# Second x buffer for the Strassen operands, with the staging tiles, sum tiles and rank products rearranged around it

A Trainium2 kernel in raw Bass, reviewed for correctness before it was run.

## The reference

~~~python
import numpy as np
import jax
import jax.numpy as jnp
def _softmax(x, axis=-1):
    return jax.nn.softmax(x, axis=axis)
def _gelu(x):
    return jax.nn.gelu(x, approximate=True)
def _silu(x):
    return jax.nn.silu(x)
def _sigmoid(x):
    return jax.nn.sigmoid(x)
def _layernorm(x, axis=-1, eps=1e-05):
    m = jnp.mean(x, axis=axis, keepdims=True)
    v = jnp.var(x, axis=axis, keepdims=True)
    return (x - m) / jnp.sqrt(v + eps)
def _scatter_add(tgt, idx, src, axis=0):
    return tgt.at[idx].add(src)
def _segment_sum(src, seg, n):
    return jax.ops.segment_sum(src, seg, n)
kernel_name = 'mk_cond_resid_d2_seqx_r4_6747dd'
def setup_inputs(seed: int=0):
    np.random.seed(seed)
    _w = jnp.asarray
    def _rec_inputs():
        import jax
        import jax.numpy as jnp
        _rk = jax.random.key(seed)
        x = -0.000125 + 0.9999 * jax.random.normal(jax.random.fold_in(_rk, 1), (8, 256, 1024), jnp.float32)
        _lenS = 256 - jax.random.randint(jax.random.fold_in(_rk, 7), (8,), 0, max(1, 256 // 4) + 1, jnp.int32)
        _lenS2 = 256 - jax.random.randint(jax.random.fold_in(_rk, 8), (8,), 0, max(1, 256 // 4) + 1, jnp.int32)
        itok_B_0_23 = jax.random.randint(jax.random.fold_in(_rk, 11), (8,), 0, 24, jnp.int32)
        itok_B_6_15 = jax.random.randint(jax.random.fold_in(_rk, 12), (8,), 6, 16, jnp.int32)
        return (x, itok_B_0_23, itok_B_6_15)
    x, itok_B_0_23, itok_B_6_15 = _rec_inputs()
    def _L0_cond_setup():
        import jax, jax.numpy as jnp
        import numpy as np
        R = 16
        ALPHA = 32
        SCALING = ALPHA / R
        SLOTS = 32
        IN_F = 1024
        OUT_F = 1024
        B, T = (8, 256)
        key = jax.random.key(seed)
        k1, k2, k3, k4, k5, k6 = jax.random.split(key, 6)
        x = jax.random.normal(k1, (B, T, IN_F), dtype=jnp.float32)
        adapter_mapping = jax.random.randint(k2, (B,), 0, SLOTS, dtype=jnp.int32)
        W = jax.random.normal(k3, (OUT_F, IN_F), dtype=jnp.float32) * 0.02
        b = jax.random.normal(k4, (OUT_F,), dtype=jnp.float32) * 0.02
        lora_As = jax.random.normal(k5, (SLOTS, IN_F, R), dtype=jnp.float32) * 0.02
        lora_Bs = jax.random.normal(k6, (SLOTS, R, OUT_F), dtype=jnp.float32) * 0.02
        return {'x': x, 'adapter_mapping': adapter_mapping, 'W': W, 'b': b, 'lora_As': lora_As, 'lora_Bs': lora_Bs}
    _L0_cond_all = _L0_cond_setup()
    _L0_cond_in = {k: v for k, v in _L0_cond_all.items() if k in ('W', 'b', 'lora_As', 'lora_Bs')}
    del _L0_cond_all
    def _L1_cond_setup():
        import jax, jax.numpy as jnp
        import numpy as np
        B, S, D_IN, D_OUT = (4, 512, 1024, 1024)
        RANK, MAX_LORAS = (16, 32)
        key = jax.random.key(seed)
        ks = jax.random.split(key, 6)
        x = jax.random.normal(ks[0], (B, S, D_IN), dtype=jnp.float32)
        adapter_ids = jax.random.randint(ks[1], (B,), 0, MAX_LORAS)
        base_weight = jax.random.normal(ks[2], (D_OUT, D_IN), dtype=jnp.float32) * D_IN ** (-0.5)
        base_bias = jax.random.normal(ks[3], (D_OUT,), dtype=jnp.float32) * 0.01
        lora_A_w = jax.random.normal(ks[4], (MAX_LORAS, RANK, D_IN), dtype=jnp.float32) * D_IN ** (-0.5)
        lora_B_w = jax.random.normal(ks[5], (MAX_LORAS, D_OUT, RANK), dtype=jnp.float32) * RANK ** (-0.5)
        return {'x': x, 'adapter_ids': adapter_ids, 'base_weight': base_weight, 'base_bias': base_bias, 'lora_A_w': lora_A_w, 'lora_B_w': lora_B_w}
    _L1_cond_all = _L1_cond_setup()
    _L1_cond_in = {k: v for k, v in _L1_cond_all.items() if k in ('base_weight', 'base_bias', 'lora_A_w', 'lora_B_w')}
    del _L1_cond_all
    return {'x': x, 'itok_B_0_23': itok_B_0_23, 'itok_B_6_15': itok_B_6_15, 'L0_cond_W': _L0_cond_in['W'], 'L0_cond_b': _L0_cond_in['b'], 'L0_cond_lora_As': _L0_cond_in['lora_As'], 'L0_cond_lora_Bs': _L0_cond_in['lora_Bs'], 'L1_cond_base_weight': _L1_cond_in['base_weight'], 'L1_cond_base_bias': _L1_cond_in['base_bias'], 'L1_cond_lora_A_w': _L1_cond_in['lora_A_w'], 'L1_cond_lora_B_w': _L1_cond_in['lora_B_w']}
def reference(x, itok_B_0_23, itok_B_6_15, L0_cond_W, L0_cond_b, L0_cond_lora_As, L0_cond_lora_Bs, L1_cond_base_weight, L1_cond_base_bias, L1_cond_lora_A_w, L1_cond_lora_B_w):
    import jax
    import jax.numpy as jnp
    def _L0_cond_ref(x, adapter_mapping, W, b, lora_As, lora_Bs):
        import jax, jax.numpy as jnp
        import numpy as np
        R = 16
        ALPHA = 32
        SCALING = ALPHA / R
        SLOTS = 32
        IN_F = 1024
        OUT_F = 1024
        B, T = (8, 256)
        base_out = jnp.einsum('bti,oi->bto', x, W) + b
        A = lora_As[adapter_mapping]
        Bm = lora_Bs[adapter_mapping]
        lora_h = jnp.einsum('bti,bir->btr', x, A)
        lora_out = jnp.einsum('btr,bro->bto', lora_h, Bm)
        return base_out + lora_out * SCALING
    def _L1_cond_ref(x, adapter_ids, base_weight, base_bias, lora_A_w, lora_B_w):
        import jax, jax.numpy as jnp
        import numpy as np
        B, S, D_IN, D_OUT = (4, 512, 1024, 1024)
        RANK, MAX_LORAS = (16, 32)
        result = jnp.einsum('bsd,od->bso', x, base_weight) + base_bias
        A = lora_A_w[adapter_ids]
        Bw = lora_B_w[adapter_ids]
        h = jnp.einsum('bsd,brd->bsr', x, A)
        lora_out = jnp.einsum('bsr,bor->bso', h, Bw)
        result = result + lora_out
        return result.astype(x.dtype)
    x = x + _L0_cond_ref(x, itok_B_0_23, L0_cond_W, L0_cond_b, L0_cond_lora_As, L0_cond_lora_Bs)
    x = x + _L1_cond_ref(x, itok_B_6_15, L1_cond_base_weight, L1_cond_base_bias, L1_cond_lora_A_w, L1_cond_lora_B_w)
    return x
_drawn_inputs = setup_inputs
def setup_inputs(seed=0):
    import zlib
    import numpy as np
    out = dict(_drawn_inputs(seed))
    spreads = {}
    factors = {'L0_cond_b': 4.125, 'L1_cond_base_bias': 8.0}
    for name, (base, spread) in spreads.items():
        noise = np.random.default_rng([zlib.crc32(name.encode()), seed]).standard_normal(out[name].shape)
        drawn = base * np.exp(spread * noise) if base else spread * noise
        out[name] = jnp.asarray(drawn.astype(out[name].dtype))
    for name, factor in factors.items():
        out[name] = (out[name] * factor).astype(out[name].dtype)
    return out
~~~

## The kernel before

This version passed the check below.

Parts that the change does not touch are left out, as marked.

~~~python
from contextlib import ExitStack
import concourse.bass as bass
from concourse import mybir
F32 = mybir.dt.float32
F32R = mybir.dt.float32r
I32 = mybir.dt.int32
ALU = mybir.AluOpType
P = 128
HALF = 512
WARM = 8
DMA = 16
KH = 4
GROUP = 2
UNIT = {"u12": 0, "u11": 1, "v21": 2, "v22": 3, "v11": 4, "u21": 5, "u22": 6, "v12": 8,
        "us4": 0, "us3": 1, "us2": 1, "vt2": 4, "us1": 5, "vt3": 8, "vt1": 8, "vt4": 2,
        "m1": 7, "d11": 9, "t2": 0, "t3": 1, "t1": 2, "t4": 1}
SLOT = {"u11": 0, "v11": 1, "u12": 2, "v21": 3, "us3": 4, "vt3": 5, "us4": 0, "v22": 2, "us2": 4, "vt2": 0,
        "us1": 1, "u22": 3, "vt1": 5, "vt4": 2, "d11": 0, "t3": 4, "t2": 5, "d21": 1, "t1": 3, "t4": 2, "d22": 6}
REST = ("12", "21", "22")
PARTS = {"u11": KH, "v11": KH, "u12": 2, "v21": 2, "d21": KH, "d22": KH}
A11, A21, A12, A22, S1, S2, S3, S4 = range(8)
B11, B21, B22, T1, T2, T3, T4 = range(7)
def lora_pair(nc, xT, U11, V11, W0, W1T, A0, B0T, A1T, B1, b0, b1, idx0, idx1, out):
    B, _, _, QW = xT.shape
    TILES = 4
    CT = P // TILES
    assert U11.shape[0] == W0.shape[1] * GROUP == KH
    KT = 2 * KH
    D = KT * P
    QUAD = KH * HALF
    T = 2 * P
    NH = D // W0.shape[4]
    RK = A0.shape[-1]
    SLOTS = A0.shape[0]
    BR = B * RK
    assert BR == P and 2 * RK == CT and NH == 2 and QW == KH * P == HALF
    STACK = 6 * RK + 2
    ORDER_M7 = (1, 2, 3, 0)
    ORDER_M6 = (2, 3, 0, 1)
    ORDER_LAST = (3, 1, 2, 0)
    with ExitStack() as ctx:
        def sb(name, shape, dt):
            return ctx.enter_context(nc.sbuf_tensor(name, shape, dt))
        def sem(name):
            return ctx.enter_context(nc.semaphore(name))
# ... lines 46 to 50 left out
        with nc.sbuf_tensor("raw_a", [P, 4, QUAD], F32) as raw_a:
            pass
        b1_hl = sb("b1_hl", [P, 2, D], F32R)
        sb("raw_a_rest", [P, 3, QUAD], F32)
        with nc.sbuf_tensor("raw_b", [P, 6, QUAD], F32) as raw_b:
            pass
        late = sb("late", [P, 6, QUAD], F32R)
        a1 = sb("a1", [P, KT, 2 * BR], F32R)
        b0w = sb("b0w", [P, KT, 2 * BR + 32], F32R)
        t_cols = sb("t_cols", [2 * RK, B], F32)
        t_sum = sb("t_sum", [P, 1], F32)
        with nc.sbuf_tensor("factor_sums", [P, 2, HALF], F32) as factor_sums:
            pass
        aa = sb("aa", [P, 2 * HALF], F32)[:, 0:HALF].rearrange("p (s k c) -> p s k c", s=2, k=KT)
        c_rows = sb("c_rows", [P, D], F32R)
        rows = sb("rows", [P, 4, HALF], F32)
        g_all = sb("g_all", [P, KT, BR], F32)
        a0_raw = sb("a0_raw", [P, 2, KT * RK], F32)
        scratch = sb("scratch", [P, 2 * BR + 2], F32)
        s_hl = sb("s_hl", [P, 2, BR], F32R)
        h_sum = sb("h_sum", [2 * RK, T], F32)
        ident = sb("ident", [P, P], F32)
        same_batch = sb("same_batch", [P, B, RK], F32)
        rb_dram = nc.dram_tensor("rb_rows", (B, STACK, D), F32, kind="Internal").ap()
        t_dram = nc.dram_tensor("t_sums", (BR, 1), F32, kind="Internal").ap()
        bias_sum = rows[:, 0:2, :].rearrange("p a n -> p (a n)")
        b1_raw = rows[:, 2:4, :].rearrange("p a n -> p (a n)")
        a1_raw = g_all[:, :, :].rearrange("p k n -> p (k n)")
# ... lines 79 to 88 left out
        CW = HALF
        c_hl = [c_rows[0:NH * CT, part * CW:(part + 1) * CW] for part in range(2)]
        gt_raw = g_all[:, KH:KT, :].rearrange("p k n -> p (k n)")
        def raw(name):
            at = UNIT[name]
            return raw_a[:, at, :] if at < 4 else raw_b[:, at - 4, :]
        def raw_k(name, k, n=1):
            return raw(name)[:, k * HALF:(k + n) * HALF]
        def op(name, part):
            return ops[:, SLOT[name], part, :]
        def op_k(name, part, k, n=1):
            return op(name, part)[:, k * HALF:(k + n) * HALF]
        def d22(part, k):
            return late[:, 4 + part, k * HALF:(k + 1) * HALF]
        def t_op(t, part, k):
            if t == B22:
                return d22(part, k)
            return op_k({B11: "d11", B21: "d21", T1: "t1", T2: "t2", T3: "t3", T4: "t4"}[t], part, k)
        xr = raw("v22").rearrange("p (j n) -> p j n", j=4)
        def x_op(j, part):
            return late[:, part if j <= A22 else 2 + part, (j % 4) * HALF:(j % 4 + 1) * HALF]
        stage_q = raw_a[:, 0:3, :].rearrange("p s (k n) -> p (s k) n", n=HALF)
        p1_c = [rows[:, 2, :], stage_q[:, 4, :]]
        c11 = [rows[:, 3, :], stage_q[:, 5, :]]
        u2 = [stage_q[:, 0, :], stage_q[:, 6, :]]
        u3 = [stage_q[:, 1, :], stage_q[:, 7, :]]
        u4 = [stage_q[:, 2, :], stage_q[:, 8, :]]
        c21, c22, c12 = u2, u3, u4
        def s_raw(j, b):
            if b == 0 and j in (S3, S4):
                return rows[:, 2 if j == S3 else 3, :]
            return {S1: rows[:, 0, :], S2: rows[:, 1, :], S3: stage_q[:, 9, :], S4: stage_q[:, 10, :]}[j]
        def x_raw(j, b):
            return xr[:, j, :] if j <= A22 else s_raw(j, b)
        banks = [ctx.enter_context(nc.psum_tensor(f"bank{i}", [P, HALF], F32)) for i in range(8)]
        a_banks, b_banks = banks[0:KH], banks[KH:2 * KH]
        LAST = (banks[0], banks[1])
        X, Z, Y, V, W = (banks[i] for i in (4, 5, 3, 2, 0))
        warm_set = sem("warm_set")
        landed = {q: sem(f"landed_{q}") for q in ("u12", "u21", "u22", "v12", "v21", "v22")}
        first_landed = {q: [sem(f"landed_{q}_{g}") for g in range(KH)] for q in ("u11", "v11")}
        lora_landed = sem("lora_landed")
        b0t_landed = sem("b0t_landed")
        b1_landed = sem("b1_landed")
        idx_landed = sem("idx_landed")
        b0_landed = sem("b0_landed")
        bias1_landed = sem("bias1_landed")
        x_landed = [sem(f"x_landed{j}") for j in range(4)]
        a0_landed = [sem(f"a0_landed{s}") for s in range(2)]
        r_bounced = sem("r_bounced")
        b1_bounced = sem("b1_bounced")
        bounced = sem("bounced")
        rb_landed = [sem(f"rb_landed{s}") for s in range(2)]
        stored = {q: sem(f"stored_{q}") for q in ("c11", "c12", "c21", "c22")}
        last_stored = [sem(f"last_stored{n}") for n in range(2)]
        ident_made = sem("ident_made")
        masks_made = sem("masks_made")
# ... lines 146 to 203 left out
        LAST_USE = {A11: 1, A12: 2, S4: 3, A22: 4, S1: 5, S2: 6, S3: 7}
        def filled(q, n):
            ahead = list(SLOT)[:list(SLOT).index(q)]
            return n + sum(PARTS.get(p, 1) for p in ahead if SLOT[p] == SLOT[q])
        def words(v):
            return v.bitcast(F32)
        @block.sync
        def _(sp):
            def load_x(b):
                for j in (A11, A21, A12, A22):
                    if b >= 1:
                        if j != A21:
                            sp.wait_ge(op_lo[j], b)
                        for s in {A11: (S2, S3), A21: (S1, S3), A12: (S4,), A22: (S1,)}[j]:
                            sp.wait_ge(s_made[s], b)
                        sp.wait_ge(h_summed, b)
                    sp.dma_start(xr[:, j, :], xT[b, :, j, :]).then_inc(x_landed[j], DMA)
            def load_rb(b):
                if b >= 2:
                    sp.wait_ge(p_done[3], b - 1)
                    sp.wait_ge(p_done[4], b - 1)
                    sp.wait_ge(p_done[2], b - 1)
                    sp.wait_ge(z_full, b - 1)
                sp.dma_start(words(rb[b % 2]), rb_dram[b, :, :]).then_inc(rb_landed[b % 2], DMA)
            def store(b, q, h, name, tile):
                sp.wait_ge(made[name], b + 1)
                sp.dma_start(out[b * T + q * P:b * T + (q + 1) * P, h * HALF:(h + 1) * HALF], tile[b % 2]
                             ).then_inc(stored[name], DMA)
            for k in range(KH):
                for q, src in (("u11", U11), ("v11", V11)):
                    sp.dma_start(raw_k(q, k), src[k, :, :]).then_inc(first_landed[q][k], DMA)
            for q in ("u12", "v21", "u21", "v22", "v12", "u22"):
                src = W0 if q[0] == "u" else W1T
                sp.dma_start(raw(q).rearrange("p (g n) -> p g n", n=GROUP * HALF),
                             src[REST.index(q[1:]), :, :, :, :].rearrange("g p k n -> p g (k n)")
                             ).then_inc(landed[q], DMA)
# ... lines 240 to 247 left out
            def bounce(n, src, done):
                for g, part in enumerate((0, 1, 0)):
                    at = (2 * g + n) * RK
                    sp.dma_start(rb_dram[:, at:at + RK, :], words(src[:, part, :])).then_inc(done, DMA)
            sp.wait_ge(b1_split, 2)
            bounce(1, b1_hl, b1_bounced)
            sp.wait_ge(lo[SLOT["v22"]], filled("v22", 1))
            sp.wait_ge(summed["vt1"], 1)
            sp.wait_ge(bias_step, 2 * KT)
            load_x(0)
            sp.wait_ge(r_lo, NH)
            bounce(0, r_hl, r_bounced)
            sp.wait_ge(c_split, 2)
            for part in range(2):
                for j in range(NH):
                    sp.dma_start(rb_dram[:, 6 * RK + part, j * CW:(j + 1) * CW],
                                 words(c_hl[part][j * CT:j * CT + B, :])).then_inc(bounced, DMA)
            sp.wait_ge(r_bounced, 3 * DMA)
            sp.wait_ge(b1_bounced, 3 * DMA)
            sp.wait_ge(bounced, 2 * NH * DMA)
            sp.wait_ge(gt_summed, 2)
            for b in range(2):
                load_rb(b)
            for b in range(B):
                if b + 1 < B:
                    load_x(b + 1)
                if 2 <= b + 1 < B:
                    load_rb(b + 1)
                store(b, 0, 0, "c11", c11)
                store(b, 1, 0, "c21", c21)
                store(b, 1, 1, "c22", c22)
                if b + 1 < B:
                    store(b, 0, 1, "c12", c12)
            for n in range(2):
                at = n * HALF // 2
# ... lines 283 to 285 left out
            for q in ("c11", "c21", "c22"):
                sp.wait_ge(stored[q], B * DMA)
            sp.wait_ge(stored["c12"], (B - 1) * DMA)
            for n in range(2):
                sp.wait_ge(last_stored[n], DMA)
        @block.gpsimd
        def _(pool):
# ... lines 293 to 330 left out
            pool.wait_ge(masks_made, 3)
            pool.wait_ge(r_passed, NH)
            for s in range(2):
                if s:
# ... lines 335 to 339 left out
        def _(act):
# ... lines 341 to 347 left out
            def high(q):
                nc.scalar.copy(op(q, 0), raw(q)).then_inc(hi[SLOT[q]], 1)
            def high_factors(n):
                src, to, landed = ((a1_raw, a1, lora_landed), (b0t_raw, b0w, b0t_landed))[n]
                act.wait_ge(landed, B * DMA)
                nc.scalar.copy(to[:, :, 0:BR].rearrange("p k (b r) -> p b k r", b=B),
                               src.rearrange("p (b k r) -> p b k r", b=B, k=KT)).then_inc(lora_hi, 1)
                if n == 1:
                    act.wait_ge(b0_landed, DMA)
# ... lines 357 to 372 left out
                act.wait_ge(t3_kept, KH)
                if m == 0:
                    act.wait_ge(gt_copied, 2)
                nc.scalar.copy(b_banks[m][:, :], a_banks[m][:, :]).then_inc(e_put, 1)
            def high_r(h):
                act.wait_ge(r_summed, h + 1)
                nc.scalar.mul(r_hl[:, 0, h * HALF:(h + 1) * HALF], a_banks[h][:, :], 2.0).then_inc(r_hi, 1)
            def high_x(j, b):
                if j <= A22:
                    act.wait_ge(x_landed[j], (b + 1) * DMA)
                else:
                    act.wait_ge(s_made[j], b + 1)
                if b >= 1:
                    act.wait_ge(p_done[LAST_USE[j]], b)
                nc.scalar.copy(x_op(j, 0), x_raw(j, b)).then_inc(op_hi[j], 1)
            def keep_p1(b):
                act.wait_ge(p_done[1], b + 1)
                if b == 0:
                    act.wait_ge(op_lo[S3], 1)
                if b == 1:
                    act.wait_ge(lo[SLOT["t4"]], filled("t4", 1))
                if b >= 2:
                    act.wait_ge(kept["u2"], b - 1)
                    act.wait_ge(kept["u3"], b - 1)
                nc.scalar.copy(p1_c[b % 2], X[:, :]).then_inc(kept["p1"], 1)
            def put_c11(b):
                act.wait_ge(p_done[2], b + 1)
                if b == 0:
                    act.wait_ge(op_lo[S4], 1)
                if b >= 2:
                    act.wait_ge(stored["c11"], (b - 1) * DMA)
                nc.scalar.copy(c11[b % 2], X[:, :]).then_inc(made["c11"], 1)
            act.dma_start(idx[0:1, B:2 * B], idx1).then_inc(idx_landed, DMA)
            act.dma_start(idx[0:1, 0:B], idx0).then_inc(idx_landed, DMA)
            act.dma_start(b0_raw[:, :], b0).then_inc(b0_landed, DMA)
            for k in range(KH):
                high_first(k)
            high_half("u12", 0)
# ... lines 411 to 451 left out
            act.wait_ge(b1_landed, B * DMA)
            nc.scalar.copy(b1_hl[:, 0, :], b1_raw).then_inc(b1_split, 1)
            act.wait_ge(st_step, 2)
            nc.scalar.copy(s_hl[:, 0, :], s_t).then_inc(st_step, 1)
# ... lines 456 to 474 left out
            act.wait_ge(c_summed, 1)
            nc.scalar.copy(c_hl[0], b_banks[2][0:NH * CT, :]).then_inc(c_split, 1)
            act.wait_ge(c_split, 2)
            put_e(2)
# ... lines 479 to 502 left out
            for n in range(KH):
                high_d21(n)
            act.wait_ge(summed["t1"], KH)
            high("t1")
            keep_p1(0)
# ... lines 508 to 530 left out
        def _(dve):
# ... lines 532 to 538 left out
            def diagonal(k):
                for q in ("u11", "v11"):
# ... lines 541 to 543 left out
                    block_k = raw_k(q, k)[:, k * P:(k + 1) * P]
                    nc.vector.tensor_tensor(block_k, block_k, ident[:, :], ALU.add).then_inc(diag_added, 1)
            def low_first(k):
                for q in ("u11", "v11"):
# ... lines 548 to 554 left out
            def low(q):
                dve.wait_ge(hi[SLOT[q]], filled(q, 1))
                nc.vector.tensor_tensor(op(q, 1), raw(q), op(q, 0), ALU.subtract).then_inc(lo[SLOT[q]], 1)
            def combine(q, left, right, how):
                nc.vector.tensor_tensor(raw(q), raw(left), raw(right), how).then_inc(summed[q], 1)
            def low_factors(n):
                src, to = ((a1_raw, a1), (b0t_raw, b0w))[n]
                dve.wait_ge(lora_hi, n + 1)
                nc.vector.tensor_tensor(to[:, :, BR:2 * BR].rearrange("p k (b r) -> p b k r", b=B),
                                        src.rearrange("p (b k r) -> p b k r", b=B, k=KT),
                                        to[:, :, 0:BR].rearrange("p k (b r) -> p b k r", b=B),
                                        ALU.subtract).then_inc(lora_lo, 1)
                if n == 1:
                    dve.wait_ge(lora_hi, 3)
                    nc.vector.tensor_tensor(b0w[:, :, 2 * BR + 1], b0_raw[:, :], b0w[:, :, 2 * BR],
                                            ALU.subtract).then_inc(lora_lo, 1)
            def halves(v):
                v = v.rearrange("p (b k r) -> p b k r", b=B, k=KT)
# ... lines 573 to 601 left out
            def low_d22(n):
                m = ORDER_LAST[n]
                dve.wait_ge(hi[SLOT["d22"]], filled("d22", n + 1))
                nc.vector.tensor_tensor(d22(1, m), b_banks[m][:, :], d22(0, m), ALU.subtract).then_inc(lo[SLOT["d22"]], 1)
                nc.vector.tensor_tensor(raw_k("t1", m), b_banks[m][:, :], raw_k("t2", m), ALU.subtract
                                        ).then_inc(summed["t1"], 1)
            def low_d21(n):
                m = ORDER_LAST[n]
                dve.wait_ge(hi[SLOT["d21"]], filled("d21", n + 1))
                nc.vector.tensor_tensor(op_k("d21", 1, m), a_banks[m][:, :], op_k("d21", 0, m), ALU.subtract
                                        ).then_inc(lo[SLOT["d21"]], 1)
                nc.vector.tensor_tensor(raw_k("t4", m), a_banks[m][:, :], raw_k("t2", m), ALU.subtract
                                        ).then_inc(summed["t4"], 1)
            def low_x(j, b):
                dve.wait_ge(op_hi[j], b + 1)
                nc.vector.tensor_tensor(x_op(j, 1), x_raw(j, b), x_op(j, 0), ALU.subtract).then_inc(op_lo[j], 1)
            def sum_s1(b):
                dve.wait_ge(x_landed[A21], (b + 1) * DMA)
                dve.wait_ge(x_landed[A22], (b + 1) * DMA)
                if b >= 1:
                    dve.wait_ge(op_lo[S1], b)
                nc.vector.tensor_tensor(s_raw(S1, b), xr[:, A21, :], xr[:, A22, :], ALU.add).then_inc(s_made[S1], 1)
            def sum_s2(b):
                dve.wait_ge(x_landed[A11], (b + 1) * DMA)
                if b >= 1:
                    dve.wait_ge(op_lo[S2], b)
                dve.wait_ge(s_made[S1], b + 1)
                nc.vector.tensor_tensor(s_raw(S2, b), s_raw(S1, b), xr[:, A11, :], ALU.subtract).then_inc(s_made[S2], 1)
            def sum_s3(b):
                dve.wait_ge(x_landed[A11], (b + 1) * DMA)
                dve.wait_ge(x_landed[A21], (b + 1) * DMA)
                if b == 0:
                    dve.wait_ge(b1_split, 2)
                else:
                    if b == 1:
                        dve.wait_ge(lo[SLOT["t1"]], filled("t1", 1))
                    dve.wait_ge(op_lo[S3], b)
                nc.vector.tensor_tensor(s_raw(S3, b), xr[:, A11, :], xr[:, A21, :], ALU.subtract).then_inc(s_made[S3], 1)
            def sum_s4(b):
                dve.wait_ge(x_landed[A12], (b + 1) * DMA)
                if b == 0:
                    dve.wait_ge(b1_split, 2)
                else:
                    if b == 1:
                        dve.wait_ge(lo[SLOT["t1"]], filled("t1", 1))
                    dve.wait_ge(op_lo[S4], b)
                dve.wait_ge(s_made[S2], b + 1)
                nc.vector.tensor_tensor(s_raw(S4, b), xr[:, A12, :], s_raw(S2, b), ALU.subtract).then_inc(s_made[S4], 1)
            def factors(b):
                s = b % 2
                dve.wait_ge(a0_landed[s], (b // 2 + 1) * DMA)
                dve.wait_ge(g_made, NH)
                if b == 0:
                    dve.wait_ge(a_diff_lo, 1)
                if b >= 2:
                    dve.wait_ge(h_summed, b - 1)
                nc.vector.tensor_copy(aa[:, s, :, 0:RK], a0_raw[:, s, :].rearrange("p (k r) -> p k r", k=KT)
                                      ).then_inc(aa_ready, 1)
                nc.vector.tensor_copy(aa[:, s, :, RK:2 * RK], g_all[:, :, b * RK:(b + 1) * RK]).then_inc(aa_ready, 1)
            def stack_h(b):
                s = b % 2
                bank = banks[6 + s]
                dve.wait_ge(h_summed, b + 1)
                if b >= 1:
                    dve.wait_ge(h_added, b)
                nc.vector.tensor_copy(h_tmp, bank[CT:2 * CT, 0:T]).then_inc(h_moved, 1)
                for j in range(2, TILES):
                    dve.wait_ge(h_moved, b * (TILES - 1) + j - 1)
                    nc.vector.tensor_tensor(h_tmp, bank[j * CT:(j + 1) * CT, 0:T], h_tmp, ALU.add).then_inc(h_moved, 1)
                dve.wait_ge(h_moved, (b + 1) * (TILES - 1))
                if b == 0:
                    dve.wait_ge(t_landed, DMA)
                nc.vector.scalar_tensor_tensor(out=h_sum[:, :], in0=bank[0:CT, 0:T], scalar=t_cols[:, b:b + 1],
                                               in1=h_tmp, op0=ALU.add, op1=ALU.add).then_inc(h_added, 1)
                dve.wait_ge(h_added, b + 1)
                if b >= 2:
# ... lines 678 to 684 left out
                nc.vector.tensor_tensor(h_stack[s][4 * RK:6 * RK, :], h_sum[:, :], h_stack[s][0:2 * RK, :],
                                        ALU.subtract).then_inc(h_ready, 1)
            def make_u2(b):
                dve.wait_ge(p_done[6], b + 1)
# ... lines 689 to 692 left out
                if b >= 2:
                    dve.wait_ge(stored["c21"], (b - 1) * DMA)
                nc.vector.tensor_tensor(u2[b % 2], Y[:, :], p1_c[b % 2], ALU.add).then_inc(kept["u2"], 1)
            def make_u4(b):
                dve.wait_ge(p_done[5], b + 1)
                if b >= 2:
                    dve.wait_ge(stored["c12"], (b - 1) * DMA)
                dve.wait_ge(kept["u2"], b + 1)
                nc.vector.tensor_tensor(u4[b % 2], Z[:, :], u2[b % 2], ALU.add).then_inc(kept["u4"], 1)
            def make_u3(b):
                dve.wait_ge(p_done[7], b + 1)
                if b >= 2:
                    dve.wait_ge(stored["c22"], (b - 1) * DMA)
                nc.vector.tensor_tensor(u3[b % 2], Y[:, :], p1_c[b % 2], ALU.add).then_inc(kept["u3"], 1)
            def put_c21(b):
                dve.wait_ge(p_done[4], b + 1)
                dve.wait_ge(kept["u3"], b + 1)
                dve.wait_ge(kept["u4"], b + 1)
                nc.vector.tensor_tensor(c21[b % 2], V[:, :], u3[b % 2], ALU.add).then_inc(made["c21"], 1)
            def put_c22(b):
                dve.wait_ge(z_full, b + 1)
                dve.wait_ge(made["c21"], b + 1)
                nc.vector.tensor_tensor(c22[b % 2], Z[:, :], u3[b % 2], ALU.add).then_inc(made["c22"], 1)
            def put_c12_last():
                b = B - 1
                dve.wait_ge(kept["u4"], b + 1)
                for n in range(2):
                    cols = slice(n * HALF // 2, (n + 1) * HALF // 2)
# ... lines 721 to 723 left out
            def put_c12(b):
                dve.wait_ge(p_done[3], b + 1)
                dve.wait_ge(kept["u4"], b + 1)
                nc.vector.tensor_tensor(c12[b % 2], W[:, :], u4[b % 2], ALU.add).then_inc(made["c12"], 1)
            nc.vector.memset(c_rows[:, 0:HALF].bitcast(F32), 0.0).then_inc(warm_set, 1)
            nc.vector.memset(bias_sum, 0.0).then_inc(bias_zeroed, 1)
# ... lines 730 to 756 left out
            dve.wait_ge(b0_landed, DMA)
            nc.vector.tensor_tensor(b0_sum[:, :], b0_raw[:, 0:KH], b0_raw[:, KH:KT], ALU.add).then_inc(b0_summed, 1)
            dve.wait_ge(bias1_landed, DMA)
            dve.wait_ge(summed["vt3"], 1)
# ... lines 761 to 777 left out
            nc.vector.tensor_tensor(b_sums[:, :, BR:2 * BR].rearrange("p k (b r) -> p b k r", b=B),
                                    b_sum_raw.rearrange("p (b k r) -> p b k r", b=B, k=KH),
                                    b_sums[:, :, 0:BR].rearrange("p k (b r) -> p b k r", b=B), ALU.subtract
                                    ).then_inc(b_sum_lo, 1)
            bias_first(2)
            bias_first(3)
# ... lines 784 to 790 left out
            dve.wait_ge(masks_made, 3)
            nc.vector.tensor_tensor(s_t, scratch[:, 0:BR], scratch[:, BR:2 * BR], ALU.add).then_inc(st_step, 1)
            nc.vector.tensor_tensor(t_sum[:, :], scratch[:, 2 * BR:2 * BR + 1], scratch[:, 2 * BR + 1:2 * BR + 2],
                                    ALU.add).then_inc(t_summed, 1)
            dve.wait_ge(st_step, 1)
            nc.vector.tensor_tensor(s_t, s_t, same_batch[:, :, :].rearrange("p b r -> p (b r)"),
                                    ALU.mult).then_inc(st_step, 1)
            low("vt2")
            dve.wait_ge(st_step, 3)
            nc.vector.tensor_tensor(s_hl[:, 1, :], s_t, s_hl[:, 0, :], ALU.subtract).then_inc(st_step, 1)
            dve.wait_ge(b1_split, 1)
            nc.vector.tensor_tensor(b1_hl[:, 1, :], b1_raw, b1_hl[:, 0, :], ALU.subtract).then_inc(b1_split, 1)
            dve.wait_ge(summed["vt2"], 1)
            dve.wait_ge(lo[SLOT["vt3"]], filled("vt3", 1))
            combine("vt1", "v22", "vt2", ALU.subtract)
            dve.wait_ge(lo[SLOT["v21"]], filled("v21", 2))
            dve.wait_ge(bias_step, 2 * KT)
            combine("vt4", "v21", "vt2", ALU.subtract)
            low_r(0)
# ... lines 810 to 822 left out
            dve.wait_ge(d11_kept, KH)
            dve.wait_ge(r_summed, NH)
            dve.wait_ge(b1_bounced, 3 * DMA)
            combine("t2", "d11", "t3", ALU.add)
            dve.wait_ge(c_split, 1)
            nc.vector.tensor_tensor(c_hl[1], b_banks[2][0:NH * CT, :], c_hl[0], ALU.subtract).then_inc(c_split, 1)
            low("d11")
            sum_s1(0)
            sum_s2(0)
            low("t3")
            for j in (A11, A12, A22):
                low_x(j, 0)
            dve.wait_ge(lo[SLOT["vt4"]], filled("vt4", 1))
            dve.wait_ge(summed["t2"], 1)
            dve.wait_ge(lo[SLOT["d11"]], filled("d11", 1))
            low_d22(0)
            sum_s3(0)
            sum_s4(0)
            low_x(S1, 0)
            low_x(S2, 0)
            low_d22(1)
            low_x(S3, 0)
            low_x(S4, 0)
            low_d22(2)
            low_d22(3)
            low("t2")
            dve.wait_ge(lo[SLOT["t3"]], filled("t3", 1))
            low_d21(0)
            g_copy(1)
            factors(0)
            low_d21(1)
            factors(1)
            low_d21(2)
            low_d21(3)
            stack_h(0)
            low("t1")
            make_u2(0)
            low("t4")
            for j in (A11, A12):
                low_x(j, 1)
            make_u4(0)
            sum_s1(1)
            sum_s2(1)
            low_x(S2, 1)
            make_u3(0)
            put_c21(0)
            put_c22(0)
            low_x(S1, 1)
            low_x(A22, 1)
            sum_s3(1)
            sum_s4(1)
            put_c12(0)
            low_x(S3, 1)
            low_x(S4, 1)
            for b in range(1, B):
                if b >= 2:
                    low_x(S4, b)
                stack_h(b)
                if b + 1 < B:
                    factors(b + 1)
                    low_x(A11, b + 1)
                make_u2(b)
                if b + 1 < B:
                    sum_s1(b + 1)
                    sum_s2(b + 1)
                    low_x(S2, b + 1)
                    sum_s3(b + 1)
                    low_x(A12, b + 1)
                    sum_s4(b + 1)
                make_u4(b)
                if b + 1 < B:
                    low_x(S1, b + 1)
                make_u3(b)
                if b + 1 < B:
                    low_x(S3, b + 1)
                put_c21(b)
                put_c22(b)
                if b + 1 < B:
                    low_x(A22, b + 1)
                    put_c12(b)
                else:
                    put_c12_last()
        @block.tensor
        def _(pe):
# ... lines 907 to 984 left out
            pe.wait_ge(lo[SLOT["us4"]], filled("us4", 1))
            pe.wait_ge(lo[SLOT["v22"]], filled("v22", 1))
            for n, m in enumerate(ORDER_M7):
                pe.wait_ge(e1_made, n + 1)
                row_block("us4", "v22", b_banks[m], m, True).then_inc(m_done[3], 1)
            pe.wait_ge(lora_lo, 3)
            pe.wait_ge(d11_kept, 2)
# ... lines 992 to 997 left out
            r_passes(b0w[:, 0:KH, :], "v11", a_banks[0], True)
            r_passes(b0w[:, KH:KT, :], "v21", a_banks[0], False).then_inc(r_passed, 1)
            pe.wait_ge(st_copied, 1)
            r_passes(b0w[:, 0:KH, :], "vt3", a_banks[1], True)
            pe.wait_ge(b_sum_lo, 1)
            r_passes(b_sums, "v22", a_banks[1], False).then_inc(r_passed, 1)
            pe.wait_ge(st_step, 4)
            pe.wait_ge(b1_split, 2)
            for h in range(NH):
                cols = slice(h * HALF, (h + 1) * HALF)
# ... lines 1008 to 1015 left out
            pe.wait_ge(t3_kept, KH)
            pe.wait_ge(bias_step, 2 * KT)
            for j in range(NH):
                last = mm(b_banks[2][j * CT:(j + 1) * CT, :], ones_b[:, 0:CT], bias_sum[:, j * CW:(j + 1) * CW],
# ... lines 1020 to 1031 left out
            for n, m in enumerate(ORDER_LAST):
                row_block("u22", "vt4", a_banks[m], m, True).then_inc(m_done[4], 1)
                if n == 1:
                    pe.wait_ge(lo[SLOT["d22"]], filled("d22", 1))
                    pe.wait_ge(summed["t1"], 1)
                    turn(1, b_banks[3])
            def product(b, x, t, bank, start):
                pe.wait_ge(op_lo[x], b + 1)
                for k in range(KH):
                    tok = slice(k * P, (k + 1) * P)
# ... lines 1042 to 1047 left out
            def ranks(b, q, h, bank):
                return mm(bank[:, :], h_stack[b % 2][0:STACK, q * P:(q + 1) * P], rb[b % 2][:, h * HALF:(h + 1) * HALF],
                          start=False, stop=True, skip_group_check=True)
            def stacked(b):
                pe.wait_ge(h_ready, b + 1)
                pe.wait_ge(rb_landed[b % 2], (b // 2 + 1) * DMA)
                if b == 0:
                    pe.wait_ge(ones_set, 2)
            def h_product(b):
                s = b % 2
                pe.wait_ge(aa_ready, 2 * (b + 1))
                for j in (A11, A21, A12, A22):
                    pe.wait_ge(x_landed[j], (b + 1) * DMA)
                if b == 0:
                    pe.wait_ge(lo[SLOT["d22"]], filled("d22", KH))
                    pe.wait_ge(summed["t1"], KH)
                if b >= 2:
                    pe.wait_ge(h_added, b - 1)
                for k in range(KT):
                    kh, tok, j = k // KH, slice(k % KH * P, (k % KH + 1) * P), k % TILES
                    last = mm(banks[6 + s][j * CT:(j + 1) * CT, 0:T], aa[:, s, k, :],
                              xr[:, 2 * kh:2 * kh + 2, tok], start=(k < TILES), stop=(k >= KT - TILES))
                last.then_inc(h_summed, 1)
            def p1(b):
                if b == 0:
                    pe.wait_ge(lo[SLOT["d11"]], filled("d11", 1))
                    pe.wait_ge(lo[SLOT["d22"]], filled("d22", KH))
                    pe.wait_ge(summed["t1"], KH)
                else:
                    pe.wait_ge(made["c11"], b)
                product(b, A11, B11, X, True).then_inc(p_done[1], 1)
            def p2(b):
                if b == 0:
# ... lines 1081 to 1085 left out
            def p3_last():
                b = B - 1
                pe.wait_ge(made["c12"], b)
                pe.wait_ge(op_lo[S4], b + 1)
                for n in range(2):
                    cols = slice(n * HALF // 2, (n + 1) * HALF // 2)
# ... lines 1092 to 1116 left out
            def p5(b):
                if b == 0:
                    pe.wait_ge(lo[SLOT["t1"]], filled("t1", 1))
                else:
                    pe.wait_ge(made["c22"], b)
                product(b, S1, T1, Z, True).then_inc(p_done[5], 1)
            def fill_z(b):
                pe.wait_ge(kept["u4"], b + 1)
                ranks(b, 1, 1, Z).then_inc(z_full, 1)
            def p6(b):
# ... lines 1127 to 1130 left out
                else:
                    pe.wait_ge(kept["u3"], b)
                product(b, S2, T2, Y, True).then_inc(p_done[6], 1)
            def p7(b):
                if b == 0:
                    pe.wait_ge(lo[SLOT["t3"]], filled("t3", 1))
                pe.wait_ge(kept["u2"], b + 1)
                product(b, S3, T3, Y, False).then_inc(p_done[7], 1)
            h_product(0)
            for b in range(B):
                p1(b)
                p6(b)
                p2(b)
                p5(b)
                p7(b)
                if b + 1 < B:
                    h_product(b + 1)
                p4(b)
                fill_z(b)
                if b + 1 < B:
                    p3(b)
                else:
                    p3_last()
def kernel(x, itok_B_0_23, itok_B_6_15, L0_cond_W, L0_cond_b, L0_cond_lora_As, L0_cond_lora_Bs,
           L1_cond_base_weight, L1_cond_base_bias, L1_cond_lora_A_w, L1_cond_lora_B_w):
    import numpy as np
# ... lines 1157 to 1159 left out
    B, T, D = x.shape
# ... lines 1161 to 1191 left out
    for name, a in ins.items():
        a = np.ascontiguousarray(a)
        arrays[name] = a
        args.append(nc.dram_tensor(name, a.shape, mybir.dt.from_np(a.dtype), kind="ExternalInput").ap())
    out = nc.dram_tensor("out", (B * T, D), F32, kind="ExternalOutput").ap()
# ... lines 1197 to 1200 left out
~~~

## The change

The kernel now keeps two batches of x in SBUF, in the freed `v22` and `t1` units, so the loads run two batches ahead and arrive as two half-batch DMAs. To free `t1`, the staging area shrinks to two units, S3 moves into the unused half of the `aa` room, and S4 shares a row tile with S1. With x present early, the tensor engine runs the LoRA rank products of two batches back to back after every even batch, and the vector engine prepares their factors in pairs. Each store also waits for the previous store on its semaphore.

~~~diff
--- before.py
+++ after.py
@@ -60,9 +60,10 @@
         t_cols = sb("t_cols", [2 * RK, B], F32)
         t_sum = sb("t_sum", [P, 1], F32)
         with nc.sbuf_tensor("factor_sums", [P, 2, HALF], F32) as factor_sums:
             pass
-        aa = sb("aa", [P, 2 * HALF], F32)[:, 0:HALF].rearrange("p (s k c) -> p s k c", s=2, k=KT)
+        aa_room = sb("aa", [P, 2 * HALF], F32)
+        aa = aa_room[:, 0:HALF].rearrange("p (s k c) -> p s k c", s=2, k=KT)
         c_rows = sb("c_rows", [P, D], F32R)
         rows = sb("rows", [P, 4, HALF], F32)
         g_all = sb("g_all", [P, KT, BR], F32)
         a0_raw = sb("a0_raw", [P, 2, KT * RK], F32)
@@ -103,24 +104,21 @@
         def t_op(t, part, k):
             if t == B22:
                 return d22(part, k)
             return op_k({B11: "d11", B21: "d21", T1: "t1", T2: "t2", T3: "t3", T4: "t4"}[t], part, k)
-        xr = raw("v22").rearrange("p (j n) -> p j n", j=4)
+        xr = [raw(q).rearrange("p (j n) -> p j n", j=4) for q in ("v22", "t1")]
         def x_op(j, part):
             return late[:, part if j <= A22 else 2 + part, (j % 4) * HALF:(j % 4 + 1) * HALF]
-        stage_q = raw_a[:, 0:3, :].rearrange("p s (k n) -> p (s k) n", n=HALF)
+        stage_q = raw_a[:, 0:2, :].rearrange("p s (k n) -> p (s k) n", n=HALF)
         p1_c = [rows[:, 2, :], stage_q[:, 4, :]]
         c11 = [rows[:, 3, :], stage_q[:, 5, :]]
         u2 = [stage_q[:, 0, :], stage_q[:, 6, :]]
         u3 = [stage_q[:, 1, :], stage_q[:, 7, :]]
-        u4 = [stage_q[:, 2, :], stage_q[:, 8, :]]
+        u4 = [stage_q[:, 2, :], stage_q[:, 3, :]]
         c21, c22, c12 = u2, u3, u4
-        def s_raw(j, b):
-            if b == 0 and j in (S3, S4):
-                return rows[:, 2 if j == S3 else 3, :]
-            return {S1: rows[:, 0, :], S2: rows[:, 1, :], S3: stage_q[:, 9, :], S4: stage_q[:, 10, :]}[j]
+        s_raw = {S1: rows[:, 0, :], S2: rows[:, 1, :], S3: aa_room[:, HALF:2 * HALF], S4: rows[:, 0, :]}
         def x_raw(j, b):
-            return xr[:, j, :] if j <= A22 else s_raw(j, b)
+            return xr[b % 2][:, j, :] if j <= A22 else s_raw[j]
         banks = [ctx.enter_context(nc.psum_tensor(f"bank{i}", [P, HALF], F32)) for i in range(8)]
         a_banks, b_banks = banks[0:KH], banks[KH:2 * KH]
         LAST = (banks[0], banks[1])
         X, Z, Y, V, W = (banks[i] for i in (4, 5, 3, 2, 0))
@@ -132,9 +130,9 @@
         b1_landed = sem("b1_landed")
         idx_landed = sem("idx_landed")
         b0_landed = sem("b0_landed")
         bias1_landed = sem("bias1_landed")
-        x_landed = [sem(f"x_landed{j}") for j in range(4)]
+        x_landed = [[sem(f"x_landed{s}{h}") for h in range(NH)] for s in range(2)]
         a0_landed = [sem(f"a0_landed{s}") for s in range(2)]
         r_bounced = sem("r_bounced")
         b1_bounced = sem("b1_bounced")
         bounced = sem("bounced")
@@ -209,16 +207,19 @@
             return v.bitcast(F32)
         @block.sync
         def _(sp):
             def load_x(b):
-                for j in (A11, A21, A12, A22):
-                    if b >= 1:
-                        if j != A21:
-                            sp.wait_ge(op_lo[j], b)
-                        for s in {A11: (S2, S3), A21: (S1, S3), A12: (S4,), A22: (S1,)}[j]:
-                            sp.wait_ge(s_made[s], b)
-                        sp.wait_ge(h_summed, b)
-                    sp.dma_start(xr[:, j, :], xT[b, :, j, :]).then_inc(x_landed[j], DMA)
+                if b == 1:
+                    sp.wait_ge(lo[SLOT["t1"]], filled("t1", 1))
+                if b >= 2:
+                    for j in (A11, A12, A22):
+                        sp.wait_ge(op_lo[j], b - 1)
+                    for s in (S1, S2, S3, S4):
+                        sp.wait_ge(s_made[s], b - 1)
+                    sp.wait_ge(h_summed, b - 1)
+                for h in range(NH):
+                    sp.dma_start(xr[b % 2][:, 2 * h:2 * h + 2, :], xT[b, :, 2 * h:2 * h + 2, :]
+                                 ).then_inc(x_landed[b % 2][h], DMA)
             def load_rb(b):
                 if b >= 2:
                     sp.wait_ge(p_done[3], b - 1)
                     sp.wait_ge(p_done[4], b - 1)
@@ -226,8 +227,10 @@
                     sp.wait_ge(z_full, b - 1)
                 sp.dma_start(words(rb[b % 2]), rb_dram[b, :, :]).then_inc(rb_landed[b % 2], DMA)
             def store(b, q, h, name, tile):
                 sp.wait_ge(made[name], b + 1)
+                if b >= 1:
+                    sp.wait_ge(stored[name], b * DMA)
                 sp.dma_start(out[b * T + q * P:b * T + (q + 1) * P, h * HALF:(h + 1) * HALF], tile[b % 2]
                              ).then_inc(stored[name], DMA)
             for k in range(KH):
                 for q, src in (("u11", U11), ("v11", V11)):
@@ -268,10 +271,12 @@
             sp.wait_ge(gt_summed, 2)
             for b in range(2):
                 load_rb(b)
             for b in range(B):
-                if b + 1 < B:
-                    load_x(b + 1)
+                if b + 2 < B:
+                    load_x(b + 2)
+                if b == 0:
+                    load_x(1)
                 if 2 <= b + 1 < B:
                     load_rb(b + 1)
                 store(b, 0, 0, "c11", c11)
                 store(b, 1, 0, "c21", c21)
@@ -378,28 +383,24 @@
                 act.wait_ge(r_summed, h + 1)
                 nc.scalar.mul(r_hl[:, 0, h * HALF:(h + 1) * HALF], a_banks[h][:, :], 2.0).then_inc(r_hi, 1)
             def high_x(j, b):
                 if j <= A22:
-                    act.wait_ge(x_landed[j], (b + 1) * DMA)
+                    act.wait_ge(x_landed[b % 2][j // 2], (b // 2 + 1) * DMA)
                 else:
                     act.wait_ge(s_made[j], b + 1)
                 if b >= 1:
                     act.wait_ge(p_done[LAST_USE[j]], b)
                 nc.scalar.copy(x_op(j, 0), x_raw(j, b)).then_inc(op_hi[j], 1)
             def keep_p1(b):
                 act.wait_ge(p_done[1], b + 1)
-                if b == 0:
-                    act.wait_ge(op_lo[S3], 1)
                 if b == 1:
                     act.wait_ge(lo[SLOT["t4"]], filled("t4", 1))
                 if b >= 2:
                     act.wait_ge(kept["u2"], b - 1)
                     act.wait_ge(kept["u3"], b - 1)
                 nc.scalar.copy(p1_c[b % 2], X[:, :]).then_inc(kept["p1"], 1)
             def put_c11(b):
                 act.wait_ge(p_done[2], b + 1)
-                if b == 0:
-                    act.wait_ge(op_lo[S4], 1)
                 if b >= 2:
                     act.wait_ge(stored["c11"], (b - 1) * DMA)
                 nc.scalar.copy(c11[b % 2], X[:, :]).then_inc(made["c11"], 1)
             act.dma_start(idx[0:1, B:2 * B], idx1).then_inc(idx_landed, DMA)
@@ -614,40 +615,34 @@
                                         ).then_inc(summed["t4"], 1)
             def low_x(j, b):
                 dve.wait_ge(op_hi[j], b + 1)
                 nc.vector.tensor_tensor(x_op(j, 1), x_raw(j, b), x_op(j, 0), ALU.subtract).then_inc(op_lo[j], 1)
+            def x_here(j, b):
+                dve.wait_ge(x_landed[b % 2][j // 2], (b // 2 + 1) * DMA)
             def sum_s1(b):
-                dve.wait_ge(x_landed[A21], (b + 1) * DMA)
-                dve.wait_ge(x_landed[A22], (b + 1) * DMA)
+                x_here(A21, b)
+                x_here(A22, b)
                 if b >= 1:
-                    dve.wait_ge(op_lo[S1], b)
-                nc.vector.tensor_tensor(s_raw(S1, b), xr[:, A21, :], xr[:, A22, :], ALU.add).then_inc(s_made[S1], 1)
+                    dve.wait_ge(op_lo[S4], b)
+                nc.vector.tensor_tensor(s_raw[S1], x_raw(A21, b), x_raw(A22, b), ALU.add).then_inc(s_made[S1], 1)
             def sum_s2(b):
-                dve.wait_ge(x_landed[A11], (b + 1) * DMA)
+                x_here(A11, b)
                 if b >= 1:
                     dve.wait_ge(op_lo[S2], b)
                 dve.wait_ge(s_made[S1], b + 1)
-                nc.vector.tensor_tensor(s_raw(S2, b), s_raw(S1, b), xr[:, A11, :], ALU.subtract).then_inc(s_made[S2], 1)
+                nc.vector.tensor_tensor(s_raw[S2], s_raw[S1], x_raw(A11, b), ALU.subtract).then_inc(s_made[S2], 1)
             def sum_s3(b):
-                dve.wait_ge(x_landed[A11], (b + 1) * DMA)
-                dve.wait_ge(x_landed[A21], (b + 1) * DMA)
-                if b == 0:
-                    dve.wait_ge(b1_split, 2)
+                x_here(A21, b)
+                if b == 0:
+                    dve.wait_ge(b_sum_lo, 1)
                 else:
-                    if b == 1:
-                        dve.wait_ge(lo[SLOT["t1"]], filled("t1", 1))
                     dve.wait_ge(op_lo[S3], b)
-                nc.vector.tensor_tensor(s_raw(S3, b), xr[:, A11, :], xr[:, A21, :], ALU.subtract).then_inc(s_made[S3], 1)
+                nc.vector.tensor_tensor(s_raw[S3], x_raw(A11, b), x_raw(A21, b), ALU.subtract).then_inc(s_made[S3], 1)
             def sum_s4(b):
-                dve.wait_ge(x_landed[A12], (b + 1) * DMA)
-                if b == 0:
-                    dve.wait_ge(b1_split, 2)
-                else:
-                    if b == 1:
-                        dve.wait_ge(lo[SLOT["t1"]], filled("t1", 1))
-                    dve.wait_ge(op_lo[S4], b)
+                x_here(A12, b)
+                dve.wait_ge(op_lo[S1], b + 1)
                 dve.wait_ge(s_made[S2], b + 1)
-                nc.vector.tensor_tensor(s_raw(S4, b), xr[:, A12, :], s_raw(S2, b), ALU.subtract).then_inc(s_made[S4], 1)
+                nc.vector.tensor_tensor(s_raw[S4], x_raw(A12, b), s_raw[S2], ALU.subtract).then_inc(s_made[S4], 1)
             def factors(b):
                 s = b % 2
                 dve.wait_ge(a0_landed[s], (b // 2 + 1) * DMA)
                 dve.wait_ge(g_made, NH)
@@ -836,10 +831,10 @@
             dve.wait_ge(summed["t2"], 1)
             dve.wait_ge(lo[SLOT["d11"]], filled("d11", 1))
             low_d22(0)
             sum_s3(0)
+            low_x(S1, 0)
             sum_s4(0)
-            low_x(S1, 0)
             low_x(S2, 0)
             low_d22(1)
             low_x(S3, 0)
             low_x(S4, 0)
@@ -854,8 +849,9 @@
             factors(1)
             low_d21(2)
             low_d21(3)
             stack_h(0)
+            factors(2)
             low("t1")
             make_u2(0)
             low("t4")
             for j in (A11, A12):
@@ -877,22 +873,25 @@
             for b in range(1, B):
                 if b >= 2:
                     low_x(S4, b)
                 stack_h(b)
+                if b % 2 == 0:
+                    for n in (b + 1, b + 2):
+                        if n < B:
+                            factors(n)
                 if b + 1 < B:
-                    factors(b + 1)
                     low_x(A11, b + 1)
                 make_u2(b)
                 if b + 1 < B:
                     sum_s1(b + 1)
                     sum_s2(b + 1)
                     low_x(S2, b + 1)
                     sum_s3(b + 1)
                     low_x(A12, b + 1)
-                    sum_s4(b + 1)
                 make_u4(b)
                 if b + 1 < B:
                     low_x(S1, b + 1)
+                    sum_s4(b + 1)
                 make_u3(b)
                 if b + 1 < B:
                     low_x(S3, b + 1)
                 put_c21(b)
@@ -1055,19 +1054,19 @@
                     pe.wait_ge(ones_set, 2)
             def h_product(b):
                 s = b % 2
                 pe.wait_ge(aa_ready, 2 * (b + 1))
-                for j in (A11, A21, A12, A22):
-                    pe.wait_ge(x_landed[j], (b + 1) * DMA)
+                for h in range(NH):
+                    pe.wait_ge(x_landed[s][h], (b // 2 + 1) * DMA)
                 if b == 0:
                     pe.wait_ge(lo[SLOT["d22"]], filled("d22", KH))
                     pe.wait_ge(summed["t1"], KH)
                 if b >= 2:
                     pe.wait_ge(h_added, b - 1)
                 for k in range(KT):
                     kh, tok, j = k // KH, slice(k % KH * P, (k % KH + 1) * P), k % TILES
                     last = mm(banks[6 + s][j * CT:(j + 1) * CT, 0:T], aa[:, s, k, :],
-                              xr[:, 2 * kh:2 * kh + 2, tok], start=(k < TILES), stop=(k >= KT - TILES))
+                              xr[s][:, 2 * kh:2 * kh + 2, tok], start=(k < TILES), stop=(k >= KT - TILES))
                 last.then_inc(h_summed, 1)
             def p1(b):
                 if b == 0:
                     pe.wait_ge(lo[SLOT["d11"]], filled("d11", 1))
@@ -1142,10 +1141,12 @@
                 p6(b)
                 p2(b)
                 p5(b)
                 p7(b)
-                if b + 1 < B:
-                    h_product(b + 1)
+                if b % 2 == 0:
+                    for n in (b + 1, b + 2):
+                        if n < B:
+                            h_product(n)
                 p4(b)
                 fill_z(b)
                 if b + 1 < B:
                     p3(b)
~~~

## The check

The check is the build for the chip, then a run in the instruction-level simulator with its race detector on. The run must end, and the outputs must be finite and agree with the reference within bounds. The ways it can end:

A. it passes
B. a data race: two accesses to the same memory (SBUF, PSUM or DRAM) that nothing orders, a PSUM bank conflict among them
C. a semaphore race: a wait that different increments can meet, or an increment or clear that is not ordered with a wait and can change what the wait sees
D. deadlock or hang: instructions wait on each other for ever, whether the build finds the cycle, the simulator stops, or the run times out
E. NaN or inf turns up in an output or on the way
F. wrong values: finite, but they differ from the reference by more than the check allows
G. a read of memory that was never written or still holds another tile's data, or an access out of bounds
H. the build refuses the kernel: no space, an operand or instruction that the hardware rules do not allow, or a check of the builder such as low-precision accumulation
I. the chip stops the program with an error

## The review, before the run

**x buffers.** `xr[0]` is unit 3 and `xr[1]` is unit 2.
- First fill of unit 2: `sp.wait_ge(lo[SLOT["t1"]], filled("t1", 1))`. `low("t1")` itself waits for the ACT copy, so both readers of raw t1 are done. The old tenants of unit 2 (`u4[1]`, S3, S4) have moved out.
- Refill for batch b waits for `op_lo` of A11, A12 and A22, for all four `s_made`, and for `h_summed`, each at b-1. Those are the readers of batch b-2: three ACT/DVE splits, four sums and one rank product. A21 is read only by S1, S3 and the rank product.
- `x_landed[b % 2][j // 2]` at `(b // 2 + 1) * DMA`: A11 and A21 are half 0, A12 and A22 half 1, matching `2 * h:2 * h + 2`. Every wait on a value precedes the next DMA on that semaphore. `sum_s3` dropping its A11 wait is harmless, since A21 is in the same half.

**Staging.** Chunks in use are 0, 1, 2, 3 (t2's unit) and 4, 5, 6, 7 (t4's unit), with none repeated. Only chunk 3 is new. Its first write is `make_u4(1)`, long after t2's readers: p1(0) waits `summed["t1"]`, the t4 split follows `summed["t4"]`, and the t2 split precedes p6.

**S1 and S4 in `rows[:, 0]`.**
- `sum_s4(b)` waits `op_lo[S1]` at b+1 and `s_made[S2]` at b+1, so S1's split and its use in S2 are over.
- `sum_s1(b)` waits `op_lo[S4]` at b.
- All three DVE sequences issue `low_x(S1)` before `sum_s4`, and `low_x(S4, b)` before `sum_s1(b + 1)`.
- S2's overwrite after S4 read it is covered through that same S4 wait.

**S3 in the second half of `aa_room`.** This overlays `factor_sums`. `sum_s3(0)` waits `b_sum_lo`, which fits a raw B sum in that half. Later trips wait `op_lo[S3]`.

**Removed ACT waits.** `keep_p1(0)` overwrites `b1_raw`. PE waited `b1_split` at 2 before p1, so `p_done[1]` carries that order.

**Rank products.** They run as 0; 1, 2; 3, 4; 5, 6; 7. Factors are issued as 0, 1, 2; 3, 4; 5, 6; 7.
- h_product(2) waits `aa_ready` 6, `h_added` 1 and `x_landed[0]` 32. h_product(4) waits 10, 3 and 48.
- `factors(4)` needs `h_summed` 3, already met by h_product(2).
- Bank 6 is rewritten only after the `h_added` of its previous reader, and likewise bank 7. PE on one and DVE on the other are different banks, which the Trainium skill's PSUM page allows.

**Deadlock.** SP issues load_x(2) before load_x(1). The former needs only batch-0 work and h_product(0). The latter needs `low("t1")`, which follows `factors(2)`, and that depends on no x(1). PE takes h_product(1) and (2) after p7(0), when both loads can have been issued. load_x(4) follows the batch-1 stores and needs nothing from iteration 2 after h_product(4). The new `stored` wait concerns a store that SP has already issued. It also leaves one DMA at a time per `stored` semaphore, the discipline the skill's DMA page asks for.

**Shapes and numerics.** The sums keep their formulas. The two-plane DMA slices agree on both sides. S3 is a full 512 columns, written before it is read.

**Least trust.** `factors(2)` now sits before `low("t1")` and needs `a0_landed[0]` at 32, while the code that issues the A0 loads is not shown. If that DMA were queued behind something needing t1 or x(1), the engines would lock. A gate on `aa_ready`, `h_summed` or `h_added` from batch 0 would be met. The unseen ACT order must also split S1 before S4. The exact use of `factor_sums` is likewise inferred.

Chances: A 0.78, B 0.06, C 0.03, D 0.07, E 0.005, F 0.03, G 0.01, H 0.01, I 0.005.
Forecast: A

## The result

The version passed the check. It also gave the right result on a Trainium2 chip.

## An earlier try

An earlier version of this change failed with a semaphore race:

~~~text
SemaphoreRace: DVE (I-1718) waits for semaphore $134 stored_c21 >= 96, which can be met by SP (I-228) (incremented it to 96) and also by SP (I-241) (incremented it to 112): on hardware the wait may pass after either.
~~~

From that version to this one:

~~~diff
--- before.py
+++ after.py
@@ -222,18 +222,20 @@
             def load_rb(b):
                 if b >= 2:
                     sp.wait_ge(p_done[3], b - 1)
                     sp.wait_ge(p_done[4], b - 1)
                     sp.wait_ge(p_done[2], b - 1)
                     sp.wait_ge(z_full, b - 1)
                 sp.dma_start(words(rb[b % 2]), rb_dram[b, :, :]).then_inc(rb_landed[b % 2], DMA)
             def store(b, q, h, name, tile):
                 sp.wait_ge(made[name], b + 1)
+                if b >= 1:
+                    sp.wait_ge(stored[name], b * DMA)
                 sp.dma_start(out[b * T + q * P:b * T + (q + 1) * P, h * HALF:(h + 1) * HALF], tile[b % 2]
                              ).then_inc(stored[name], DMA)
             for k in range(KH):
                 for q, src in (("u11", U11), ("v11", V11)):
                     sp.dma_start(raw_k(q, k), src[k, :, :]).then_inc(first_landed[q][k], DMA)
             for q in ("u12", "v21", "u21", "v22", "v12", "u22"):
                 src = W0 if q[0] == "u" else W1T
                 sp.dma_start(raw(q).rearrange("p (g n) -> p g n", n=GROUP * HALF),
                              src[REST.index(q[1:]), :, :, :, :].rearrange("g p k n -> p g (k n)")
~~~

## Why

**The evidence that decides.** The earlier try lacked only the two new lines in `store` and failed with SemaphoreRace; with them the check passes. The message is about `stored_c21 >= 96`. In `make_u2(b)` the wait is `(b - 1) * DMA`, so 96 is b = 7. Store 5 raises the count to 96 and store 6 raises it to 112.

**What used to order the stores.** Store 6 needs `made["c21"]` at 7. Before the change, `load_x(7)` sat in SP trip 6, after the batch-5 stores. DVE trip 6 ran `low_x(A11, 7)`, which needs that load, before `put_c21(6)`. So store 6 could start only after a load queued behind store 5 had landed. The Trainium skill's DMA page says a semaphore increment lands only after every earlier write from the same DMA engine, so a load spread over all 16 engines and fully landed implies store 5 had landed.

The change moves `load_x(7)` to trip 5, ahead of store 5. For b = 2 to 6, `make_u2(b)` is still preceded by `low_x(A11, b + 1)`, whose load SP issues in trip b - 1, behind store b - 2. For b = 7 that step is skipped by `if b + 1 < B`. That matches the one trip named. That the race detector reasons this way is an inference.

**The repair.** `sp.wait_ge(stored[name], b * DMA)` keeps one store in flight per semaphore, so 96 can only be store 5. It cannot lock: the awaited store was issued earlier by the same engine and waits for nothing further. The same line covers c11, c22 and c12, whose waits have the same form.

**Loads and rank products.** On PE, `h_product(b + 2)` stands before `p4(b)` in even trips. Its three sources all come early enough.
- x: in SP trip b, `load_x(b + 2)` stands before `store(b, 1, 0, "c21", c21)`. Behind that store it would lock (not run): PE would hold `p4(b)` back waiting for x, and SP would wait for a c21 that needs `p4(b)`.
- Factors: in DVE trip b, `factors(b + 2)` precedes `put_c21(b)`. Under the old one-per-trip placing it would follow `put_c21(b)`, which waits for `p_done[4]`, while PE waited for `aa_ready` before `p4(b)` (not run).
- Bank: `h_added` at b + 1 comes from `stack_h(b)`, earlier in DVE trip b.

**Refill of x.** `load_x(b)` waits for `op_lo`, `s_made` and `h_summed` at b - 1, which covers every reader of batch b - 2 in the same buffer. `load_x(1)` waits until `low("t1")` has read unit 2.

**S1 and S4 in one tile.** `dve.wait_ge(op_lo[S1], b + 1)` in `sum_s4` and `dve.wait_ge(op_lo[S4], b)` in `sum_s1` order the reuse. Since `low_x(S1)` runs on DVE too, it must stand before `sum_s4`. With the old order `sum_s4(0)`, `low_x(S1, 0)`, DVE would wait for its own later instruction (not run).

**Not settled.** The A0 loads, the ACT order and the exact use of `factor_sums` lie in left-out lines. The pass shows that they fit, not by what margin.

## On a chip

This version also gave the right result on a Trainium2 chip, so what stays open is other timings: a run shows one order of DMA completions. The Trainium skill's DMA page says that two DMAs in flight on one semaphore can fill a count between them before the first has landed, and the tool message says "on hardware the wait may pass after either"; how the simulator itself times the single increments is not shown.

## The review in hindsight

The forecast was right. The deciding step was "It also leaves one DMA at a time per `stored` semaphore, the discipline the skill's DMA page asks for"; the earlier try shows that this line separates a pass from a semaphore race.

There is one real flaw of weight. That step is the tail of the deadlock paragraph and carries no numbers. The review did not ask what had ordered stores 5 and 6 before: the landing of `load_x(7)`, issued between them, which its move to trip 5 takes away. Counting `make_u2(7)`, which waits for 96, against stores 5 and 6 would have shown why the line is needed.

It placed least trust in `factors(2)` and the A0 loads, where no shown run failed.

The closings of the x refill, the S1/S4 tile, the `h_added` and `aa_ready` counts and the SP load order hold against the code.

## What to carry to other kernels

When a load is moved to an earlier trip, ask what else its landing used to order. Here, by the code, it kept successive stores on one semaphore apart, and the earlier try failed in the last trip, where DVE no longer waits for a load issued behind store 5 before it waits for 96. For each wait on a middle value of a DMA semaphore, check that the next DMA that it does not count cannot start before the counted ones have landed, or that the waiting engine has already waited for a load, queued behind them by the same engine and, like each of them, spread over all 16 engines, to land; and count the last trips separately, because their guards drop instructions.
